# A change to a kernel

A Trainium2 kernel in Tile. Each change is traced through the code before it is run; then its result is given, and at the end why.

## The inputs

The reference program's inputs, by name, type and shape:

~~~text
L0_attn_inputs: float32 [16, 256, 128]
L0_attn_Wq: float32 [128, 32]
L0_attn_Wk: float32 [128, 32]
L0_attn_Wvdown: float32 [128, 32]
L0_attn_Wvup: float32 [32, 128]
L0_ffn_w_gate: int32 [384, 128]
L0_ffn_w_up: int32 [384, 128]
L0_ffn_w_down: int32 [128, 384]
L1_attn_Wq: float32 [4, 128, 128]
L1_attn_Wk: float32 [4, 128, 128]
L1_attn_Wv: float32 [4, 128, 128]
L1_attn_Wo: float32 [4, 128, 128]
L1_attn_bo: float32 [4, 128]
L1_attn_ln1_g: float32 [4, 128]
L1_attn_ln1_b: float32 [4, 128]
L1_attn_W1: float32 [4, 128, 512]
L1_attn_b1: float32 [4, 512]
L1_attn_W2: float32 [4, 512, 128]
L1_attn_b2: float32 [4, 128]
L1_attn_ln2_g: float32 [4, 128]
L1_attn_ln2_b: float32 [4, 128]
L1_ffn_phi: float32 [128, 64, 32]
L1_ffn_W: float32 [64, 128, 128]
L1_ffn_b: float32 [64, 128]
L2_attn_Wq: float32 [128, 128]
L2_attn_Wk: float32 [128, 128]
L2_attn_Wv: float32 [128, 128]
L2_attn_Wo: float32 [128, 128]
L2_ffn_w1: float32 [128, 512]
L2_ffn_b1: float32 [512]
L2_ffn_w2: float32 [512, 128]
L2_ffn_b2: float32 [128]
L3_attn_in_proj_w: float32 [128, 512]
L3_attn_conv_w: float32 [256, 4]
L3_attn_conv_b: float32 [256]
L3_attn_B_proj_w: float32 [128, 1024]
L3_attn_C_proj_w: float32 [128, 1024]
L3_attn_dt_bias: float32 [16]
L3_attn_A_log: float32 [16]
L3_attn_D_param: float32 [16]
L3_attn_out_proj_w: float32 [256, 128]
L3_attn_resid_mix_m: float32 [2, 128]
L3_attn_mamba_scale: float32 [128]
L3_attn_m_fc_w: float32 [128, 512]
L3_attn_m_proj_w: float32 [512, 128]
L3_attn_m_mlp_scale: float32 [128]
L3_attn_resid_mix_a: float32 [2, 128]
L3_attn_q_w: float32 [128, 128]
L3_attn_k_w: float32 [128, 32]
L3_attn_v_w: float32 [128, 32]
L3_attn_o_w: float32 [128, 128]
L3_attn_q_gain: float32 [16]
L3_attn_attn_scale: float32 [128]
L3_attn_a_fc_w: float32 [128, 512]
L3_attn_a_proj_w: float32 [512, 128]
L3_attn_a_mlp_scale: float32 [128]
L3_ffn_gate_w: float32 [128, 8]
L3_ffn_w1: float32 [8, 128, 512]
L3_ffn_w2: float32 [8, 512, 128]
~~~

## The kernel

This version passes the check below. Parts that the changes do not touch are left out, as marked.

~~~python
import math
from contextlib import ExitStack, contextmanager
import numpy as np
import concourse.bass as bass
import concourse.tile as tile
from concourse import mybir
from concourse._compat import with_exitstack
F32 = mybir.dt.float32
I32 = mybir.dt.int32
BF16 = mybir.dt.bfloat16
AF = mybir.ActivationFunctionType
ALU = mybir.AluOpType
AX = mybir.AxisListType
PSUM = bass.MemoryType.PSUM
NB, SEQ, P, D = 16, 256, 128, 128
NG, NT, GT = 8, 4, 512
BANKS = {"mm": 2, "s": 2, "o": 2, "t": 2}
MAMBA_BANKS = {"s": 6, "o": 2, "mm": "s", "t": "s"}
LAST_BANKS = {"s": 5, "sum": 2, "xin": 1, "mm": "s", "t": "s"}
ONE_RING = {"s": 8, "mm": "s", "t": "s"}
RING_BANKS = {"s": 7, "o": 1, "mm": "s", "t": "s"}
NEG = -(2.0**100)
SCAN_HEADS = [8 * c + 2 * j + u for c in range(2) for u in range(2) for j in range(4)]
LN_EPS = 1e-5
RMS_EPS = float(np.finfo(np.float32).eps)
class Pack:
    def __init__(self):
        self.parts, self.at, self.n = [], {}, 0
    def add(self, name, a):
        a = np.asarray(a)
        a = a.reshape(a.shape[0], -1)
        self.at[name] = (self.n, a.shape[1])
        self.n += a.shape[1]
        self.parts.append(a)
    def array(self):
        return np.ascontiguousarray(np.concatenate(self.parts, axis=1))
def rows_to_partitions(w):
    w = np.asarray(w)
    return w.reshape(-1, P, w.shape[1]).transpose(1, 0, 2)
def heads_padded(w):
    out = np.zeros((D, 4, 32), w.dtype)
    out[:, :, :16] = w.reshape(D, 4, 16)
    return out.reshape(D, 128)
def constants():
# ... lines 45 to 52 left out
    c.add("iota", np.tile((p % 64).astype(f), (P, 1)))
# ... lines 54 to 62 left out
    for name, fn in (("cos", np.cos), ("sin", np.sin)):
        c.add(name, np.tile(fn(ang).astype(f).reshape(2, P, 4).transpose(1, 0, 2), (1, 2, 1)))
    return c
def attention_constants():
    p = np.arange(P) % 32
    c = Pack()
    c.add("sel", ((p[:, None] < 12) & (p[:, None] % 4 == np.arange(4)[None, :])).astype(np.float32))
    c.add("rows", np.tile((p[:, None] < 12).astype(np.float32), (1, P)))
    return c
# ... lines 72 to 141 left out
def idle(n):
    for _ in range(n):
        yield
def bc(ap, axis, n):
    ap = ap.unsqueeze(axis)
    shape = list(ap.shape)
    shape[axis] = n
    return ap.to_broadcast(shape)
class Ctx:
    def __init__(self, tc, const, work, psum):
        self.tc, self.nc = tc, tc.nc
        self.c, self.work, self.psum = const, work, psum
        self.turn = 0
        self.banks = {}
        self.cb = {}
    def t(self, shape, tag, bufs=None, pool=None, dt=F32):
        return (pool or self.work).tile(list(shape), dt, tag=tag, name=tag, bufs=bufs)
    def ps(self, tag):
        if isinstance(self.banks[tag], str):
            tag = self.banks[tag]
        return self.psum.tile([P, 512], F32, tag=tag, name="ps_" + tag, bufs=self.banks[tag])
    def interleave(self, steps, depth, lead, order=1):
        steps, active = list(steps), []
        leads = [lead] * len(steps) if isinstance(lead, int) else list(lead)
        while steps or active:
            if steps and len(active) < depth and (not active or active[-1][1] >= active[-1][2]):
                active.append([steps.pop(0), 0, leads.pop(0)])
            for a in active[::order]:
                a[1] += 1
                if next(a[0], self) is self:
                    active.remove(a)
    def copy(self, out, in_):
        self.turn += 1
        if self.turn % 2:
            self.nc.vector.tensor_copy(out, in_)
        else:
            self.nc.scalar.copy(out, in_)
    def rsqrt(self, out, in_, scale, eps):
        n = int(np.prod(in_.shape[1:]))
        g = self.nc.gpsimd
        g.tensor_scalar(out, in_, scale, eps, ALU.mult, ALU.add)
        g.tensor_tensor(out, out, self.mhalf[:, :n], ALU.pow)
    def stats(self, src, kept=""):
        v = self.nc.vector
        bufs = 1 if kept else 6
        st = self.t([P, NT, 6], "ln_st", 3)
        mv = self.t([P, NT, 2], "ln_mv" + kept, bufs)
        for k in range(NT):
            v.bn_stats(out=st[:, k, :], in_=src[:, k, :])
        for k in range(NT):
            v.bn_aggr(out=mv[:, k, :], in_=st[:, k, :])
        rs = self.t([P, NT], "ln_rs" + kept, bufs)
        self.rsqrt(rs, mv[:, :, 1], 1.0, LN_EPS)
        return mv, rs
    def normed(self, out, src, mv, rs):
        for k in range(NT):
            self.nc.vector.tensor_scalar(
                out[:, k, :], src[:, k, :], mv[:, k, 0:1], rs[:, k : k + 1], ALU.subtract, ALU.mult
            )
    def stats_nb(self, src, kept=None):
        mv, rs = self.stats(src)
        g = self.nc.gpsimd
        nb, to = kept or (self.t([P, NT], "ln_nb", 6), rs)
        g.tensor_scalar(nb, mv[:, :, 0], -1.0, None, ALU.mult)
        g.tensor_tensor(nb, nb, rs, ALU.mult)
        if kept:
            g.tensor_copy(to, rs)
        return nb, to
    def normed_act(self, out, src, nb, rs):
        for t in range(NT):
            self.nc.scalar.activation(
                out[:, t, :], src[:, t, :], AF.Identity, bias=nb[:, t : t + 1], scale=rs[:, t : t + 1]
            )
    def norm_to(self, out, src, wait=1):
        mv, rs = self.stats(src)
        for _ in range(wait):
            yield
        self.normed(out, src, mv, rs)
    def norm(self, src, tag, bufs=2, wait=1):
        out = self.t([P, NT, D], tag, bufs)
        yield from self.norm_to(out, src, wait)
        return out
    def residual(self, x, y, wait=1):
        n = yield from self.norm(y, "ln_y", 2, wait)
        self.nc.gpsimd.tensor_tensor(x, x, n, ALU.add)
    def rmsnorm(self, src, tag, bufs=2, wait=0):
# ... lines 228 to 239 left out
    def transposed_ps(self, src, cols=slice(0, D)):
        out = self.ps("t")
        n = cols.stop - cols.start
        for k in range(NT):
            self.nc.tensor.transpose(out[:n, k * P : (k + 1) * P], src[:, k, cols], self.c["ident"])
        return out
    def transposed(self, src, tag, bufs=2, cols=slice(0, D)):
        n = cols.stop - cols.start
        ps = self.transposed_ps(src, cols)
        out = self.t([n, GT], tag, bufs)
        self.copy(out, ps[:n, :])
        return out
    def mm(self, out, lhsT, rhs, start=True, stop=True):
        self.nc.tensor.matmul(out, lhsT=lhsT, rhs=rhs, start=start, stop=stop, skip_group_check=True)
    def tokens_ps(self, xT, w):
        out = self.ps("mm").rearrange("p (t d) -> p t d", t=NT)
        xs = [xT] if len(xT.shape) == 2 else [xT[:, k, :] for k in range(xT.shape[1])]
        ws = [w] if len(w.shape) == 2 else [w[:, k, :] for k in range(w.shape[1])]
        for k in range(NT):
            for j, (a, b) in enumerate(zip(xs, ws, strict=True)):
                self.mm(out[:, k, :], a[:, k * P : (k + 1) * P], b, j == 0, j == len(xs) - 1)
        return out
    def tokens(self, xT, w, tag, bufs=2):
        ps = self.tokens_ps(xT, w)
        out = self.t([P, NT, D], tag, bufs)
        self.copy(out, ps)
        return out
    def attention_pools(self):
# ... lines 268 to 279 left out
        with self.tc.tile_pool(name="att", bufs=1) as pool:
            got = self.load(pool, "att")
            nc.vector.tensor_copy(self.sel, got["sel"])
            for n, a in (("ident", self.c["ident"]), ("negmask", self.c["negmask"]), ("rows", got["rows"])):
                nc.vector.tensor_copy(self.cb[n], a)
    def variants(self, src, tag):
        nc, mask = self.nc, self.c["head8"]
        out = self.t([P, 4, GT], tag, 2)
        for v in (0, 1):
            nc.scalar.activation(out[:, v, :], src, AF.Copy, scale=mask[:, v : v + 1])
        nc.gpsimd.tensor_tensor(out[:, 2:4, :], bc(src, 1, 2), bc(mask[:, 2:4], 2, GT), ALU.mult)
        return out
    def values_put(self, g, v, src):
        to = self.vm[g % 2][:, :, v, :].rearrange("p t (r n) -> p t r n", r=4)
        lo = 16 * (v % 2)
        self.nc.scalar.copy(to[:, :, :, lo : lo + 8], src)
    def turns(self, items, kinds=None):
        now = 0
        items = [[item[0], 0, item[1], item[2] if len(item) > 2 else None] for item in items]
        while items:
            order = items[:]
            if kinds:
                order.sort(key=lambda item: kinds[now % 2].index(item[3]))
            for item in order:
                for _ in range(min(3, now - item[0] + 1 - item[1])):
                    item[1] += 1
                    item[3] = next(item[2], self)
                    if item[3] is self:
                        items.remove(item)
                        break
            now += 1
    def attention_stage(self, head, early, first, tail, beside=iter(())):
        got = [{} for _ in range(NG)]
        heads = [head(g, got[g]) for g in range(NG)]
        for _ in range(first):
            next(heads[0])
        self.attention_pools()
        for _ in heads[0]:
            pass
        def batch(g, b):
            yield from self.attention(g, b, got[g])
            if b == 1:
                yield from tail(g, got[g]["yT"])
        items = [(12 * g + 6 * b, batch(g, b), "by query") for g in range(NG) for b in range(2)]
        items = items[::-1] + [(12 * g - early, heads[g]) for g in range(1, NG)] + [(9, beside)]
        with self.tc.manual_schedule():
            self.turns(items, ([None, "by query", "values", "by key"], ["values", "by key", None, "by query"]))
    def attention(self, g, b, got):
        nc, v_ = self.nc, self.nc.vector
# ... lines 329 to 335 left out
        for i in range(3):
            t, q, keys, vs = (0, q0, q0, slice(0, 4)) if i == 0 else (1, q1, both, slice(2 * i - 2, 2 * i))
            ss = [self.ps("s") for _ in rows]
            n = vs.stop - vs.start
# ... lines 340 to 356 left out
        tp = self.ps("mm")
# ... lines 358 to 365 left out
        for i in range(3):
# ... lines 367 to 376 left out
            if i < 2:
                at, n = e.rearrange("p r (v t n) -> p r v t n", v=2, t=2)[:, :, :, 0, :], 2
            else:
                at, n = e.rearrange("p r (v n) -> p r v n", v=4), 4
            nc.gpsimd.affine_select(
                at, at, [[0, 4], [0, n], [1, P]], ALU.is_ge, 0.0, base=0, channel_multiplier=-1
            )
            es.append(e)
            if i < 2:
                yield
# ... lines 387 to 395 left out
        for v in range(4):
# ... lines 397 to 400 left out
            if v % 2:
                yield "values" if v == 1 else None
        oT = self.t([P, GT], "at_oT", 1)
        nc.scalar.copy(oT, o)
        yield
        tp = self.ps("mm")
        for j in range(4):
            nc.tensor.transpose(tp[:, j * P : (j + 1) * P], oT[:, j * P : (j + 1) * P], self.c["ident"])
        yield from idle(2)
        y = self.t([P, 2, 4, 2, 2, 8], "at_y", 2)
        tp = tp.rearrange("p (w t r u n) -> p w t r u n", w=2, t=2, r=4, u=2)
        rec = self.t([P, 2, 2, 4, 2], "at_rec", 2)
        v_.reciprocal(rec, tp[:, :, :, :, :, 8])
        for w in range(2):
            v_.tensor_tensor(y[:, :, :, w], tp[:, w, :, :, :, 0:8], bc(rec[:, w], 4, 8), ALU.mult)
        yield
        tp = self.ps("mm")
        for t in range(2):
            at = y[:, t].rearrange("p r w u n -> p (r w u n)")
# ... lines 420 to 424 left out
    def blocks_transposed(self, e, n, tag):
        tp = self.ps("t")
        for j in range(n):
            self.nc.tensor.transpose(tp[:, j * P : (j + 1) * P], e[:, j * P : (j + 1) * P], self.c["ident"])
        out = self.t([P, 512], tag, 3)
        self.nc.vector.tensor_copy(out[:, : n * P], tp[:, : n * P])
        return out
    def mlp_hidden(self, xT, w1, func, b1=None, bufs=2):
        out = self.t([P, 4, GT], "mlp_h", bufs)
        for f in range(4):
            ps = self.ps("s")
            self.mm(ps, w1[:, f * P : (f + 1) * P], xT)
            bias = 0.0 if b1 is None else b1[:, f : f + 1]
            self.nc.scalar.activation(out[:, f, :], ps, func, bias=bias)
        return out
# ... lines 440 to 454 left out
        ps = k.ps("s")
# ... lines 456 to 463 left out
    def by_feature(src, tag):
        ps = k.transposed_ps(src)
        out = k.t([P, GT], tag, 2)
        nc.scalar.copy(out, ps)
        return out
    def scores(qk, b):
        s = k.ps("s")
        k.mm(s, ident, negs, True, False)
        for t in range(2):
            q = qk[0][:, (2 * b + t) * P : (2 * b + t + 1) * P]
            k.mm(s[:, t * SEQ : (t + 1) * SEQ], q, qk[1][:, b * SEQ : (b + 1) * SEQ], False, t == 1)
        return s
# ... lines 476 to 488 left out
    def weights(sc, nm):
        e = k.t([P, 512], "e", 4)
        sm = k.t([P, 2], "sm", 6)
        for t in range(2):
            sl = slice(t * SEQ, (t + 1) * SEQ)
            nc.scalar.activation(
                e[:, sl], sc[:, sl], AF.Exp, bias=nm[:, t : t + 1], scale=-scale, accum_out=sm[:, t : t + 1]
            )
        return e, sm
    def weights_T(e):
        tp = k.ps("s")
        for j in range(4):
            nc.tensor.transpose(tp[:, j * P : (j + 1) * P], e[:, j * P : (j + 1) * P], k.c["ident"])
        eT = k.t([P, 512], "eT", 3)
        nc.scalar.copy(eT, tp)
        return eT
    def product(eT, val, b):
        ps = k.ps("s")
        for t in range(2):
            for kb in range(2):
                at = (2 * t + kb) * P
                k.mm(ps[:, t * D : (t + 1) * D], eT[:, at : at + P], val[:, 2 * b + kb, :], kb == 0, kb == 1)
        return ps
    def divided(o, ps, sm, b):
        v.reciprocal(sm, sm)
        to = o[:, 2 * b : 2 * b + 2, :]
        v.tensor_tensor(to, ps[:, : 2 * D].rearrange("p (t d) -> p t d", t=2), bc(sm, 2, D), ALU.mult)
# ... lines 516 to 521 left out
        xT = by_feature(xn, "xT")
# ... lines 523 to 532 left out
        ps = k.tokens_ps(xT, wfull)
# ... lines 534 to 563 left out
        xT = by_feature(xn, "xfT")
# ... lines 565 to 584 left out
        ps = k.tokens_ps(h, down)
# ... lines 586 to 610 left out
def rest_of_l0(k, x, z, y):
    yield from k.residual(x, y, 3)
    yield
    nb, rs = k.stats_nb(x)
    yield from idle(3)
    k.normed_act(z, x, nb, rs)
# ... lines 617 to 631 left out
    def ffn(i, g):
        late = i == 3 and g in k.over
        yield from l1_ffn(k, z[g], ws[i], rows[f"b2{i}"], xn[g] if late else z[g])
        if i == 3 and not late:
            yield from idle(2)
            yield from k.residual(x[g], z[g], 2)
            yield
            yield from then(g, 2)
    at = [0, 5, 11, 16, 22] + [32 + 8 * n for n in range(4 * NG - 5)]
    items = []
# ... lines 642 to 645 left out
    items = sorted(items, key=lambda item: -item[0])
    with k.tc.manual_schedule():
        k.turns(items + [(0, rest_of_l0(k, x[NG - 1], z[NG - 1], y7))])
def l1_norm_T(k, z, g, b, wait, then):
    xn = yield from k.norm(z, "xn", 2, wait)
    yield from idle(then)
    ps = k.transposed_ps(xn)
    out = k.t([P, GT], "xT", 2)
    k.nc.scalar.activation(out, ps, AF.Identity, bias=b, scale=g)
    return out
# ... lines 656 to 661 left out
        ps = k.ps("s")
# ... lines 663 to 666 left out
    ps = k.ps("o").rearrange("p (t d) -> p t d", t=NT)
# ... lines 668 to 678 left out
    heads = [slice(32 * h, 32 * h + 32) for h in range(4)]
    tiles = lambda b: [slice((2 * b + t) * P, (2 * b + t + 1) * P) for t in range(2)]
# ... lines 681 to 684 left out
    ps = k.ps("mm")
    k.mm(ps, w["wq"], hT)
    qT = k.t([P, GT], "qT", 2)
    nc.scalar.activation(qT, ps, AF.Copy, scale=0.25)
    ps = k.ps("mm")
    k.mm(ps, w["wk"], hT)
    kT = k.t([P, GT], "kT", 3)
    nc.scalar.activation(kT, ps, AF.Identity, bias=k.c["one16"])
# ... lines 693 to 698 left out
        ps = k.ps("mm").rearrange("p (t n) -> p t n", t=2)
# ... lines 700 to 732 left out
    tp = k.ps("mm")
# ... lines 734 to 740 left out
    tp = k.ps("mm")
# ... lines 742 to 746 left out
    cps = k.ps("mm")[:, : 3 * 65].rearrange("p (u n) -> p u n", u=3)
# ... lines 748 to 756 left out
    at = ctx[:, 1:4, 0:64]
# ... lines 758 to 791 left out
    ols = [k.ps("mm")[:, : 2 * 68].rearrange("p (t n) -> p t n", t=2) for _ in halves]
# ... lines 793 to 808 left out
    tp = k.ps("mm").rearrange("p (t h n) -> p t h n", t=NT, h=4)
# ... lines 810 to 820 left out
    ps = k.tokens_ps(catT, w["wo"])
    v.tensor_tensor(z, ps, z, ALU.add)
def soft_inputs(k, x, pool):
    xs = k.dram.tile([P, NG, NT, D], F32, tag="xs", name="xs")
    xn = [pool.tile([P, NT, D], F32, tag=f"mxn{g}", name=f"mxn{g}") for g in range(NG)]
    def fill(g, wait=1):
        k.nc.sync.dma_start(out=xs[:, g], in_=x[g])
        nb, rs = k.stats_nb(x[g])
        yield from idle(wait)
        k.normed_act(xn[g], x[g], nb, rs)
    return xs, xn, fill
def soft_end(k, x, xs, rt, back):
    v, gp = k.nc.vector, k.nc.gpsimd
    k.nc.sync.dma_start(out=back, in_=xs)
    st = k.t([P, NT, 6], "ln_st", 3)
    mv = k.t([P, NT, 2], "ln_mv", 6)
    for t in range(NT):
        v.bn_stats(out=st[:, t, :], in_=x[:, t, :])
    for t in range(NT):
        v.bn_aggr(out=mv[:, t, :], in_=st[:, t, :])
    rs = k.t([P, NT], "ln_rs", 6)
    gp.tensor_tensor(rs, mv[:, :, 1], rt, ALU.mult)
    gp.tensor_tensor(rs, rs, rt, ALU.mult)
    k.rsqrt(rs, rs, 1.0, LN_EPS)
    gp.tensor_tensor(rs, rs, rt, ALU.mult)
    yield from idle(2)
    k.normed(x, x, mv, rs)
    gp.tensor_tensor(x, back, x, ALU.add)
def stage_soft_moe(k, x, w, wdram, bdram, xn, xs, fill):
    nc, v = k.nc, k.nc.vector
    ident = k.c["ident"]
    phi = w["phi"]
    blocks, bs = 8, 2 * P
    sums = k.t([P, 2, NB], "sums", 1)
    xT = {}
    tile_of = lambda b, t: (b // 2, 2 * (b % 2) + t)
    lgs = [k.t([P, 2, NB, bs], f"lg{i}", 1) for i in range(2)]
    y = k.t([P, 2, NB, D + 1], "my", 1)
    nc.gpsimd.memset(y[:, :, :, D : D + 1], 1.0)
    top = [k.t([P, 2, NB], "mtop", 4)]
    nc.gpsimd.memset(top[0], NEG)
    fade, less = {}, {}
    quarter = k.t([P, P], "mquarter", 1, dt=BF16)
    v.tensor_copy(quarter, w["quarter"])
    bias = k.t([P, 16 * D], "mbias", 1, dt=BF16)
    def biases():
        left = k.t([P, 16 * D], "mdisp", 3)
        nc.gpsimd.memset(left, 0.0)
        for i in range(3):
            nc.sync.dma_start(out=left[32 * i : 32 * i + 4, :], in_=bdram)
        nc.gpsimd.tensor_copy(bias, left)
        for i in (1, 2):
            for at in (slice(32, 64), slice(64, P))[i - 1 :]:
                nc.gpsimd.tensor_tensor(left[at, :], left[at, :], bias[at, :], ALU.subtract)
                nc.gpsimd.tensor_copy(bias[at, :], left[at, :])
    def late(g):
        y = k.t([P, NT, D], "slT", 3)
        yield from k.norm_to(y, xn[g])
        nc.gpsimd.tensor_tensor(x[g], x[g], y, ALU.add)
        yield
        yield from fill(g)
    def logits(n):
        lg = lgs[n % 2]
        part = k.t([P, 2, NB], "mpart", 2)
        for b in range(NB):
            if n == 0 and b % 2 == 0:
                xT[b // 2] = k.transposed(xn[b // 2], f"mxT{b // 2}", 1)
            ps = k.ps("s").rearrange("p (t n) -> p t n", t=2)
            for t in range(2):
                g, at = tile_of(b, t)
                k.mm(ps[:, t, :], xT[g][:, at * P : (at + 1) * P], phi[:, n * bs : (n + 1) * bs])
            nc.scalar.copy(lg[:, :, b, :], ps)
            v.tensor_reduce(part[:, :, b], ps, AX.X, ALU.max)
            yield
        new = k.t([P, 2, NB], "mtop", 4)
        v.tensor_tensor(new, top[-1], part, ALU.max)
        f = fade[n] = k.t([P, 2, NB], "mfade", 3)
        v.tensor_tensor(f, top[-1], new, ALU.subtract)
        nc.scalar.activation(f, f, AF.Exp)
        top.append(new)
        less[n] = k.t([P, 2, NB], "mless", 3)
        v.tensor_scalar(less[n], new, -1.0, None, ALU.mult)
    def slots(n):
        lg = lgs[n % 2]
        disp, rest = {}, []
        def maxima(c, t):
            src = lg[:, t, :, c * P : (c + 1) * P]
            e = disp[c, t] = k.t([P, NB, P], "mdisp", 3)
            m = k.t([P, P], "mm", 1)
            v.tensor_tensor(e[:, 0:8, :], src[:, 0:8, :], src[:, 8:16, :], ALU.max)
            v.tensor_tensor(e[:, 0:4, :], e[:, 0:4, :], e[:, 4:8, :], ALU.max)
            v.tensor_tensor(e[:, 0:2, :], e[:, 0:2, :], e[:, 2:4, :], ALU.max)
            v.tensor_tensor(m, e[:, 0, :], e[:, 1, :], ALU.max)
            v.tensor_tensor(e, src, bc(m, 1, NB), ALU.subtract)
            nc.scalar.activation(e, e, AF.Exp)
        def weights(c, t):
            e = disp[c, t]
            s = k.t([P, 4, P], "msum", 1)
            v.tensor_tensor(s, e[:, 0:4, :], e[:, 4:8, :], ALU.add)
            for i in (8, 12):
                v.tensor_tensor(s, s, e[:, i : i + 4, :], ALU.add)
            for i in (2, 1):
                v.tensor_tensor(s[:, 0:i, :], s[:, 0:i, :], s[:, i : 2 * i, :], ALU.add)
            r = k.t([P, P], "mrec", 1)
            v.reciprocal(r, s[:, 0, :])
            v.tensor_tensor(e, e, bc(r, 1, NB), ALU.mult)
        def inputs(c, half):
            out = k.t([P, 8, P], "slT", 3)
            for q in range(2):
                ps = k.ps("mm").rearrange("p (b n) -> p b n", b=4)
                for i in range(4):
                    b = 8 * half + 4 * q + i
                    for t in range(2):
                        g, at = tile_of(b, t)
                        k.mm(ps[:, i, :], xn[g][:, at, :], disp[c, t][:, b, :], t == 0, t == 1)
                nc.scalar.copy(out[:, 4 * q : 4 * q + 4, :], ps)
            return out
        def experts(c, half, slT):
            pss = [k.ps("mm") for _ in range(2)]
            at = (2 * n + c) * D
            for ps in pss:
                k.mm(ps, quarter, bc(bias[:, at : at + D], 1, 4), True, False)
            for q, ps in enumerate(pss):
                for i in range(4):
                    for e in range(4):
                        k.mm(
                            ps[32 * e : 32 * e + 32, i * P : (i + 1) * P],
                            slT[:, 4 * q + i, 32 * e : 32 * e + 32],
                            wc[c][:, e, :],
                            False,
                            True,
                        )
                b = 8 * half + 4 * q
                nc.scalar.copy(y[:, c, b : b + 4, 0:D], ps.rearrange("p (b n) -> p b n", b=4))
        wc = []
        for c in range(2):
            at = 2 * n + c
            wc.append(k.t([P, 4, D], "mw", 2))
            nc.sync.dma_start(out=wc[c].rearrange("p n d -> p (n d)"), in_=wdram[:, at * 512 : (at + 1) * 512])
        maxima(0, 0)
        yield
        maxima(0, 1)
        yield
        weights(0, 0)
        yield
        maxima(1, 0)
        yield
        weights(0, 1)
        yield
        yield
        yield
        a = inputs(0, 0)
        yield
        b = inputs(0, 1)
        yield
        weights(1, 0)
        yield
        maxima(1, 1)
        yield
        experts(0, 0, a)
        yield
        weights(1, 1)
        yield
        yield
        a = inputs(1, 0)
        yield
        experts(1, 0, a)
        yield
        experts(0, 1, b)
        yield
        b = inputs(1, 1)
        yield
        experts(1, 1, b)
    def share(n):
        lg = lgs[n % 2]
        got = k.t([P, 2, NB], "mgot", 2)
        f = fade[n]
        for b in range(NB):
            for t in range(2):
                at = lg[:, t, b, :]
                nc.scalar.activation(at, at, AF.Exp, bias=less[n][:, t, b : b + 1])
            tp = k.ps("t")
            for c in range(2):
                for t in range(2):
                    at = (2 * c + t) * P
                    nc.tensor.transpose(tp[:, at : at + P], lg[:, t, b, c * P : (c + 1) * P], ident)
            e = k.t([P, 512], "meT", 2)
            nc.scalar.copy(e, tp)
            ps = k.ps("o")[:, : 2 * (D + 1)].rearrange("p (t n) -> p t n", t=2)
            for t in range(2):
                for c in range(2):
                    at = (2 * c + t) * P
                    k.mm(ps[:, t, :], e[:, at : at + P], y[:, c, b, :], c == 0, c == 1)
            for t in range(2):
                g, at = tile_of(b, t)
                if n:
                    v.scalar_tensor_tensor(x[g][:, at, :], x[g][:, at, :], f[:, t, b : b + 1], ps[:, t, 0:D], ALU.mult, ALU.add)
                else:
                    v.tensor_copy(x[g][:, at, :], ps[:, t, 0:D])
            nc.scalar.copy(got[:, :, b], ps[:, :, D])
            if n == blocks - 1 and b % 2:
                parts.append(end(b // 2, f, got))
            yield
        if n == 0:
            v.tensor_copy(sums, got)
        elif n < blocks - 1:
            v.tensor_tensor(sums, sums, f, ALU.mult)
            v.tensor_tensor(sums, sums, got, ALU.add)
    def end(g, f, got):
        bs = slice(2 * g, 2 * g + 2)
        r = k.t([P, 2, 2], "mend", 3)
        v.tensor_tensor(r, sums[:, :, bs], f[:, :, bs], ALU.mult)
        v.tensor_tensor(r, r, got[:, :, bs], ALU.add)
        rt = k.over[g] if g in k.over else k.t([P, NT], "mendt", 3)
        v.reciprocal(rt.rearrange("p (b t) -> p t b", b=2), r)
        if g in k.over:
            return
        back = k.t([P, NT, D], "slT", 3)
        yield from soft_end(k, x[g], xs[:, g], rt, back)
        yield
        if g == 0:
            k.stats_nb(x[g], k.kept)
    for n in range(-2, blocks):
        parts = [
            share(n) if n >= 0 else None,
            logits(n + 2) if n + 2 < blocks else None,
            slots(n + 1) if 0 <= n + 1 < blocks else None,
        ]
        if n == -2:
# ... lines 1050 to 1056 left out
def stage_l2_attn(k, x, w, xs, decays):
    nc, v = k.nc, k.nc.vector
    def beside():
        for g, rt in k.over.items():
            yield from soft_end(k, x[g], xs[:, g], rt, k.t([P, NT, D], "back", 1))
            yield
        yield from decays
    def head(g, got):
        yield
        if g == 0:
            xn = k.t([P, NT, D], "xn", 1)
            k.normed_act(xn, x[g], *k.kept)
            yield from idle(3)
        else:
            xn = yield from k.norm(x[g], "xn", 1, 2)
            yield
        ps = k.transposed_ps(xn)
        xT = k.t([P, GT], "xT", 2)
        nc.scalar.copy(xT, ps)
        yield from idle(2)
        ps = k.ps("mm")
        k.mm(ps, w["wk"], xT)
        got["kT"] = k.t([P, GT], "kT", 3)
        nc.scalar.copy(got["kT"], ps)
        yield
        ps = k.ps("mm")
        k.mm(ps, w["wq"], xT)
        got["qT"] = k.t([P, GT], "qT", 2)
        v.tensor_scalar(got["qT"], ps, 8.0**-0.5, None, ALU.mult)
        yield
        got["km"] = k.variants(got["kT"], "km")
        yield from idle(6)
        got["qm"] = k.variants(got["qT"], "qm")
        yield from idle(2)
        ps = k.tokens_ps(xT, w["wv"]).rearrange("p t (r v d) -> p t r v d", r=4, v=4)
        for n in range(4):
            k.values_put(g, n, ps[:, :, :, n, :])
        yield
    def tail(g, yT):
        yield
        ps = k.tokens_ps(yT, w["wo"])
        y = k.t([P, NT, D], "y", 2)
        nc.scalar.copy(y, ps)
        yield
        yield from k.residual(x[g], y, 2)
        if g == 0:
            yield from idle(2)
            mv, rs = k.stats(x[g])
            yield from idle(2)
            nc.scalar.copy(k.kept2[0], mv)
            nc.scalar.copy(k.kept2[1], rs)
    k.attention_stage(head, 10, 4, tail, beside())
def l2_ffn(k, x, w, b2, got=None):
    v = k.nc.vector
# ... lines 1111 to 1116 left out
    ps = k.transposed_ps(xn)
    xT = k.t([P, GT], "nT", 3)
# ... lines 1119 to 1122 left out
        ps = k.ps("s")
# ... lines 1124 to 1127 left out
    ps = k.tokens_ps(h, w["w2"].rearrange("p (c n) -> p c n", c=4))
# ... lines 1129 to 1136 left out
    yield
def l3_decays(k, rows, lm, pool):
    nc, v = k.nc, k.nc.vector
    e = k.t([P, 16], "sp_e", 1, pool)
# ... lines 1141 to 1164 left out
        for at in (0, SEQ):
# ... lines 1166 to 1182 left out
    ps = k.transposed_ps(xm)
# ... lines 1184 to 1186 left out
    ps = k.transposed_ps(n)
# ... lines 1188 to 1193 left out
        ps = k.ps("mm")
# ... lines 1195 to 1211 left out
        ps = k.ps("mm")
# ... lines 1213 to 1215 left out
        ps = k.ps("t")
# ... lines 1217 to 1222 left out
def l3_scan(k, g, xm, w, lm, got):
# ... lines 1224 to 1226 left out
    def project(j):
        out = []
        for name in "BC":
            ps = k.ps("mm")
            k.mm(ps, w[name][:, j * P : (j + 1) * P], got["xmT"])
            s = k.t([P, GT], name + "T", 4)
            nc.scalar.copy(s, ps)
            out.append(s)
        pairs.append(out)
# ... lines 1236 to 1240 left out
    for t in range(10):
        if t < 8:
            n, new = SEQ * (t % 2), []
            for i in range(2):
                B, C = pairs[2 * (t // 2) + i]
# ... lines 1246 to 1258 left out
            v.scalar_tensor_tensor(yc, yc, w["D"][:, t // 8 : t // 8 + 1], y, ALU.mult, ALU.add)
# ... lines 1260 to 1278 left out
    ps = k.tokens_ps(val, w["out"].rearrange("p (c n) -> p c n", c=2))
# ... lines 1280 to 1282 left out
def scaled(k, w, row):
    w = w.rearrange("p (c n) -> p c n", n=D)
    k.nc.vector.tensor_tensor(w, w, bc(row, 1, w.shape[1]), ALU.mult)
# ... lines 1286 to 1298 left out
    ps = k.transposed_ps(n)
# ... lines 1300 to 1304 left out
        ps = k.ps("s")
# ... lines 1306 to 1310 left out
    ps = k.tokens_ps(h, proj.rearrange("p (c n) -> p c n", c=4))
    yield
    v.tensor_tensor(x, ps, x, ALU.add)
    yield
def l3_rotated(k, xa, w, bufs=1, pool=None):
    nc, v = k.nc, k.nc.vector
    sq = k.t([P, NT, D], "rms_sq", min(bufs, 2))
    nc.gpsimd.tensor_tensor(sq, xa, xa, ALU.mult)
    yield from idle(3)
    ss = k.t([P, NT], "rms_ss", 3)
    v.tensor_reduce(ss, sq, AX.X, ALU.add)
    rs = k.t([P, NT], "rms_rs", 3)
    k.rsqrt(rs, ss, 1.0 / D, RMS_EPS)
    yield from idle(2)
    n = k.t([P, NT, D], "n", bufs)
    v.tensor_tensor(n, xa, bc(rs, 2, D), ALU.mult)
    yield
    ps = k.transposed_ps(n)
    nT = k.t([P, GT], "nT", bufs)
    nc.scalar.copy(nT, ps)
    yield from idle(2)
    qkv = k.t([P, NT, 288], *(("gate", 2) if pool else ("qkv", 1)))
    for t in range(NT):
        ps = k.ps("mm")
        k.mm(ps[:, :288], nT[:, t * P : (t + 1) * P], w["qkv"])
        nc.scalar.copy(qkv[:, t, :], ps[:, :288])
        if t % 2:
            yield
    qk = qkv[:, :, 0:256].rearrange("p t (h d) -> p t h d", d=8)
    sq = k.t([P, NT, 256], *(("val", 2) if pool else ("sq", 1)))
    tmp = sq.rearrange("p t (h d) -> p t h d", d=8)
    nc.gpsimd.tensor_tensor(tmp, qk, qk, ALU.mult)
    vs = k.t([P, NT, 32], "vs", 1 if pool else 2, pool)
    nc.gpsimd.tensor_copy(vs, qkv[:, :, 256:288])
    yield from idle(3)
    ss = k.t([P, NT * 32], "ss", 2)
    v.tensor_reduce(ss, sq.rearrange("p t (h d) -> p (t h) d", d=8), AX.X, ALU.add)
    v.tensor_scalar(ss, ss, 1.0 / 8, RMS_EPS, ALU.mult, ALU.add)
    yield
    nc.scalar.activation(ss, ss, AF.Sqrt)
    yield
    v.reciprocal(ss, ss)
    yield from idle(2)
    v.tensor_tensor(qk, qk, bc(ss.rearrange("p (t h) -> p t h", t=NT), 3, 8), ALU.mult)
    yield
    x1, x2 = qk[:, :, :, 0:4], qk[:, :, :, 4:8]
    trig = {n: bc(k.c[n].rearrange("p (t d) -> p t d", t=NT), 2, 32) for n in ("cos", "sin")}
    rot = k.t([P, NT, 256], "rot", 1, pool)
    r4 = rot.rearrange("p t (h d) -> p t h d", d=8)
    nc.gpsimd.tensor_tensor(r4[:, :, :, 0:4], x1, trig["cos"], ALU.mult)
    nc.gpsimd.tensor_tensor(r4[:, :, :, 4:8], x2, trig["cos"], ALU.mult)
    yield
    v.tensor_tensor(tmp[:, :, :, 0:4], x2, trig["sin"], ALU.mult)
    v.tensor_tensor(tmp[:, :, :, 4:8], x1, trig["sin"], ALU.mult)
    yield from idle(2)
    v.tensor_tensor(r4[:, :, :, 0:4], r4[:, :, :, 0:4], tmp[:, :, :, 0:4], ALU.add)
    v.tensor_tensor(r4[:, :, :, 4:8], r4[:, :, :, 4:8], tmp[:, :, :, 4:8], ALU.subtract)
    return rot, vs
def l3_gqa(k, x, xa, w, gain, mix, first):
    nc, v = k.nc, k.nc.vector
    def head(g, got):
        if g == 0:
            yield
            rot, vs = first
        else:
            rot, vs = yield from l3_rotated(k, xa[g], w)
        yield
        ps = k.transposed_ps(rot, slice(P, 2 * P))
        got["kT"] = k.t([P, GT], "kT", 3)
        nc.scalar.copy(got["kT"], ps)
        yield
        got["qT"] = k.t([P, GT], "qT", 2)
        v.tensor_scalar(got["qT"], k.transposed_ps(rot, slice(0, P)), gain, 1.0 / math.sqrt(8.0), ALU.mult, ALU.mult)
        yield
        got["km"] = k.variants(got["kT"], "km")
        yield from idle(6)
        for t in range(NT):
            src = vs[:, t, :].rearrange("p (r d) -> p r d", r=4)
            to = k.vm[g % 2][:, t].rearrange("p v (r n) -> p v r n", r=4)
            for u in range(2):
                nc.scalar.copy(to[:, u::2, :, 16 * u : 16 * u + 8], bc(src, 1, 2))
        yield from idle(2)
        got["qm"] = k.variants(got["qT"], "qm")
        yield
    def tail(g, yT):
        yield
        ps = k.tokens_ps(yT, w["o"])
        y = k.t([P, NT, D], "y", 2)
        nc.scalar.copy(y, ps)
        yield
        nc.gpsimd.tensor_tensor(xa[g], xa[g], y, ALU.add)
        yield
        if g == 0:
            ss = k.t([P, NT], "last_ss", 1)
            sq = k.t([P, D], "last_sq", 1)
            for t in range(NT):
                nc.scalar.activation(sq, xa[g][:, t, :], AF.Square, accum_out=ss[:, t : t + 1])
            yield
            k.rsqrt(k.kept[0], ss, 1.0 / D, RMS_EPS)
    k.attention_stage(head, 26, 5, tail, next_mix(k, x[NG - 1], xa[NG - 1], mix, k.kept2))
def next_mix(k, x, xm, mix, norm):
    nc = k.nc
    n0 = k.t([P, NT, D], "y", 2)
    k.normed(n0, x, *norm)
    nc.gpsimd.tensor_tensor(n0, n0, bc(mix[:, D : 2 * D], 1, NT), ALU.mult)
    yield from idle(2)
    nc.vector.tensor_tensor(xm, xm, bc(mix[:, 0:D], 1, NT), ALU.mult)
    nc.gpsimd.tensor_tensor(xm, xm, n0, ALU.add)
    yield
def stage_trunk(k, x, l2, b2, w, rows, lm, xm, first, pool):
    nc, v = k.nc, k.nc.vector
    mix_m, mix_a = rows["resid_mix_m"], rows["resid_mix_a"]
    msum = k.t([P, D], "msum", 1)
    k.scan_val = [k.t([P, NT, 16, 32], f"scan_val{i}", 1) for i in range(2)]
    got = [{} for _ in range(NG)]
    def before(g):
        yield from l2_ffn(k, x[g], l2, b2, k.kept2 if g == 0 else None)
        yield from idle(at[g] - 23 - early[g])
        if g == 0:
            nc.gpsimd.tensor_tensor(msum, mix_m[:, 0:D], mix_m[:, D : 2 * D], ALU.add)
# ... lines 1431 to 1444 left out
    def behind(g):
        yield from l3_mid_mlp(k, xm[g], w["mfc"], w["mproj"])
        if g == NG - 1:
            nc.vector.tensor_copy(k.kept2[0], got[g]["norm"][0])
            nc.vector.tensor_copy(k.kept2[1], got[g]["norm"][1])
        else:
            yield from next_mix(k, x[g], xm[g], mix_a, got[g]["norm"])
    def rotate():
        first.extend((yield from l3_rotated(k, xm[0], w, 3, pool)))
    at = [23 + 8 * g for g in range(NG)]
    early = [4 * min(g, 2) + 8 * max(g - 2, 0) for g in range(NG)]
    items = [(at[g] - 2, l3_scan(k, g, xm[g], w, lm, got[g])) for g in range(NG)]
# ... lines 1457 to 1465 left out
    slots, sums = {}, {}
# ... lines 1467 to 1481 left out
        ps = k.transposed_ps(n)
# ... lines 1483 to 1496 left out
        ps = k.tokens_ps(h, w["aproj"].rearrange("p (c n) -> p c n", c=4))
# ... lines 1498 to 1510 left out
        ps = k.transposed_ps(xn[g])
        xT = k.t([P, GT], "xT", 2)
        nc.scalar.copy(xT, ps)
        yield
        ps = k.ps("s")
# ... lines 1516 to 1533 left out
        ps = k.ps("s")
# ... lines 1535 to 1550 left out
        ps = k.ps("s")
# ... lines 1552 to 1560 left out
        slot = slots[q] = k.t([P, 2, rows], "slot", 3)
# ... lines 1562 to 1565 left out
        def one_hot(i):
            b, r = nb * q + i, i * ne + 2 * pair
            hot = k.t([P, 2, P], "hot", 6)
            by_expert = hot.rearrange("p t (e c) -> p t e c", e=2)
            v.tensor_tensor(by_expert, bc(iota, 1, 2), bc(slots[q][:, :, r : r + 2], 3, cap), ALU.is_equal)
            back = k.t([P, 2, P], "back", 6)
            at = b * ne + 2 * pair
            nc.gpsimd.tensor_tensor(
                back.rearrange("p t (e c) -> p t e c", e=2), by_expert, bc(probs[:, :, at : at + 2], 3, cap), ALU.mult
            )
            return hot, back
# ... lines 1577 to 1609 left out
        ps = k.ps("s").rearrange("p (b d) -> p b d", b=nb)
# ... lines 1611 to 1641 left out
    items = []
    for q in range(4):
        items += [(23 + 8 * q + 2 * pair, pair_of(q, pair)) for pair in range(4)]
    items = items[::-1] + [((16, 24, 32, 40)[q], selection(q)) for q in range(4)]
# ... lines 1646 to 1649 left out
def program(ctx: ExitStack, tc: tile.TileContext, xin, dram, at, out):
    nc = tc.nc
    pool = lambda name, side="left", **kw: tc.tile_pool(name=name, bufs=1, side=side, **kw)
    weights = {}
    def opened(name, side):
        weights[name] = pool(name, side)
        return weights[name].__enter__()
    def closed(name):
        weights[name].__exit__(None, None, None)
    def load(p, name, only=None, dt=F32):
        got = {}
        for n, (a, width) in at[name].items():
            if only is not None and n not in only:
                continue
            src = dram[name][:, a : a + width]
            t = p.tile([src.shape[0], width], dt, tag=f"{name}_{n}", name=f"{name}_{n}")
            nc.sync.dma_start(out=t, in_=src)
            got[n] = t
        return got
    def load_rows(p, name):
        n = dram[name].shape[1]
        t = p.tile([P, n], F32, tag=name, name=name)
        nc.sync.dma_start(out=t, in_=dram[name].to_broadcast([P, n]))
        return {x: t[:, a : a + w] for x, (a, w) in at[name].items()}
    base = ctx.enter_context(pool("base"))
    p0 = opened("w0", "right")
    x = [base.tile([P, NT, D], F32, tag=f"x{g}", name=f"x{g}") for g in range(NG)]
    for g in range(NG):
# ... lines 1678 to 1682 left out
        elif g == 2:
            l0f = load(p0, "l0f", dt=I32)
    const.update(load(base, "const", set(at["const"]) - {"ident", "negmask"}))
    k = Ctx(tc, const, None, None)
    k.load = load
    k.mhalf = base.tile([P, P], F32, tag="mhalf", name="mhalf")
    nc.gpsimd.memset(k.mhalf, -0.5)
    k.over = {g: base.tile([P, NT], F32, tag=f"over{g}", name=f"over{g}") for g in (NG - 2, NG - 1)}
    k.kept2 = [base.tile(shape, F32, tag=f"kept2{n}", name=f"kept2{n}") for n, shape in enumerate(([P, NT, 2], [P, NT]))]
    k.kept = [base.tile([P, NT], F32, tag=f"kept{n}", name=f"kept{n}") for n in range(2)]
    rows1 = load_rows(base, "l1rows")
    @contextmanager
    def phase(name, banks=BANKS, side="left"):
        with pool("work_" + name, side) as k.work, tc.tile_pool(name="psum_" + name, bufs=1, space=PSUM) as k.psum:
            k.banks = banks
            yield
    def stage(name, side, fn, *args, banks=BANKS):
        with phase(name, banks, side):
            fn(k, x, *args)
    pa = opened("wa", "left")
    l1 = [load(pa, f"l1_{i}") for i in range(4)]
    k.dram = ctx.enter_context(tc.tile_pool(name="spill", bufs=1, space=bass.MemoryType.DRAM))
    pz = opened("z", "left")
    z = [pz.tile([P, NT, D], F32, tag=f"z{g}", name=f"z{g}") for g in range(NG)]
    hand = [pz.tile(shape, F32, tag=f"hand_{n}", name=f"hand_{n}") for n, shape in (("y", [P, NT, D]), ("xT", [P, GT]))]
    stage("l0", "left", stage_l0, l0, l0v, l0f, z, l1[0], *hand, banks=ONE_RING)
    closed("w0")
    l2 = load(opened("wb", "right"), "l2")
    psoft = opened("soft", "right")
    l1f = load(psoft, "l1f")
    xs, xn, fill = soft_inputs(k, x, psoft)
    stage("l1a", "left", stage_l1_attn, l1, rows1, z, fill, xn, *hand, banks=RING_BANKS)
    closed("z")
    closed("wa")
    stage("l1f", "left", stage_soft_moe, l1f, dram["l1fw"], dram["l1fb"], xn, xs, fill)
    closed("soft")
    pe = opened("we", "right")
    last = load(pe, "l3", {"afc", "aproj"})
    pc = opened("wc", "right")
    l3 = load(pc, "l3", set(at["l3"]) - set(last))
    l3.update(last)
    rows3 = load_rows(pc, "l3rows")
    pl = opened("lm", "right")
    lm = pl.tile([P, 16, SEQ + P], F32, tag="lm", name="lm")
    stage("l2a", "left", stage_l2_attn, l2, xs, l3_decays(k, rows3, lm, pl), banks=RING_BANKS)
    pm = opened("xm", "left")
    xm = [pm.tile([P, NT, D], F32, tag=f"xm_{g}", name=f"xm_{g}") for g in range(NG)]
    with pool("first", "left") as pf:
        first = []
        stage("l3m", "left", stage_trunk, l2, rows1["l2b2"], l3, rows3, lm, xm, first, pf, banks=MAMBA_BANKS)
        closed("lm")
        with phase("l3g", RING_BANKS):
            l3_gqa(k, x, xm, l3, l3["gain"], rows3["resid_mix_a"], first)
    closed("wc")
    pd = opened("wd", "right")
    last.update(load(pd, "moe"))
    en = [pd.tile([P, NT, D], F32, tag=f"exn{g}", name=f"exn{g}") for g in range(NG)]
    probs = pd.tile([P, 2, NB * 8], F32, tag="probs", name="probs")
# ... lines 1741 to 1745 left out
def kernel(**inputs):
    import concourse.bacc as bacc
    from concourse.bass_utils import run_bass_kernel_spmd
    inputs = {n: np.asarray(a) for n, a in inputs.items()}
# ... lines 1750 to 1753 left out
    aps = {
        n: nc.dram_tensor(n, a.shape, mybir.dt.from_np(a.dtype), kind="ExternalInput").ap() for n, a in arrays.items()
    }
    out = nc.dram_tensor("out_0", (NB, SEQ, D), F32, kind="ExternalOutput").ap()
# ... lines 1758 to 1764 left out
~~~

## The check

Each version is built for the chip and then run in the instruction-level simulator with its race detector on. The run must end, and the outputs must be finite and agree with the reference within bounds. A version can fail by a data race, a semaphore race, a deadlock, NaN or inf, wrong values, a read of memory that it has not written, or a refusal by the build. The simulator fills memory that was never written with NaN and refuses most reads of bytes that still belong to an earlier tile. Tile gives a tile its slot at its first write; tiles of one tag take their slots in the order in which the code first writes them, while other ready work may be reordered; a deadlock over slots is found when the kernel is built. The race detector takes semaphore waits and drains, with what follows from them, as order. Queue order serves between TensorE's matmuls and transposes, except in the row-tile case below; on another engine it does not order a compute instruction's write after an earlier compute instruction's read, whatever the distance. It also counts as data races, when nothing orders them, two engines on one PSUM bank and 32-partition quadrant, reads included; two matmuls from different row tiles of one tiling mode into one bank and quadrant; and two Pool instructions in which different Q7 cores both read or both write the same 16 partitions, the cores being counted from each operand's start partition. A wait on an engine's compute instruction covers its earlier compute instructions. Most reads of SBUF or PSUM bytes last written under another tensor's name are refused, padding included.

## Change 1, to the kernel above

~~~diff
--- before.py
+++ after.py
@@ -295,9 +295,9 @@
         self.nc.scalar.copy(to[:, :, :, lo : lo + 8], src)
     def turns(self, items, kinds=None):
         now = 0
-        items = [[item[0], 0, item[1], item[2] if len(item) > 2 else None] for item in items]
+        items = [[item[0], 0, *item[1:], *(None, 0)[len(item) - 2 :]] for item in items]
         while items:
-            order = items[:]
+            order = [item for item in items if item[4] <= now]
             if kinds:
                 order.sort(key=lambda item: kinds[now % 2].index(item[3]))
             for item in order:
@@ -321,7 +321,7 @@
             if b == 1:
                 yield from tail(g, got[g]["yT"])
         items = [(12 * g + 6 * b, batch(g, b), "by query") for g in range(NG) for b in range(2)]
-        items = items[::-1] + [(12 * g - early, heads[g]) for g in range(1, NG)] + [(9, beside)]
+        items = items[::-1] + [(12 * g - early, heads[g], None, 4 * g - 4) for g in range(1, NG)] + [(10, beside)]
         with self.tc.manual_schedule():
             self.turns(items, ([None, "by query", "values", "by key"], ["values", "by key", None, "by query"]))
     def attention(self, g, b, got):
@@ -402,18 +402,17 @@
                 yield "values" if v == 1 else None
         oT = self.t([P, GT], "at_oT", 1)
         nc.scalar.copy(oT, o)
-        yield
+        yield from idle(2)
         tp = self.ps("mm")
         for j in range(4):
             nc.tensor.transpose(tp[:, j * P : (j + 1) * P], oT[:, j * P : (j + 1) * P], self.c["ident"])
-        yield from idle(2)
         y = self.t([P, 2, 4, 2, 2, 8], "at_y", 2)
         tp = tp.rearrange("p (w t r u n) -> p w t r u n", w=2, t=2, r=4, u=2)
         rec = self.t([P, 2, 2, 4, 2], "at_rec", 2)
         v_.reciprocal(rec, tp[:, :, :, :, :, 8])
         for w in range(2):
             v_.tensor_tensor(y[:, :, :, w], tp[:, w, :, :, :, 0:8], bc(rec[:, w], 4, 8), ALU.mult)
-        yield
+        yield from idle(2)
         tp = self.ps("mm")
         for t in range(2):
             at = y[:, t].rearrange("p r w u n -> p (r w u n)")
@@ -849,8 +848,8 @@
 def stage_soft_moe(k, x, w, wdram, bdram, xn, xs, fill):
     nc, v = k.nc, k.nc.vector
     ident = k.c["ident"]
-    phi = w["phi"]
     blocks, bs = 8, 2 * P
+    phis = [w["phi0"]]
     sums = k.t([P, 2, NB], "sums", 1)
     xT = {}
     tile_of = lambda b, t: (b // 2, 2 * (b % 2) + t)
@@ -864,7 +863,7 @@
     v.tensor_copy(quarter, w["quarter"])
     bias = k.t([P, 16 * D], "mbias", 1, dt=BF16)
     def biases():
-        left = k.t([P, 16 * D], "mdisp", 3)
+        left = k.t([P, 16 * D], "mdisp", 4)
         nc.gpsimd.memset(left, 0.0)
         for i in range(3):
             nc.sync.dma_start(out=left[32 * i : 32 * i + 4, :], in_=bdram)
@@ -874,13 +873,17 @@
                 nc.gpsimd.tensor_tensor(left[at, :], left[at, :], bias[at, :], ALU.subtract)
                 nc.gpsimd.tensor_copy(bias[at, :], left[at, :])
     def late(g):
-        y = k.t([P, NT, D], "slT", 3)
+        y = k.t([P, NT, D], "slT", 2)
         yield from k.norm_to(y, xn[g])
         nc.gpsimd.tensor_tensor(x[g], x[g], y, ALU.add)
         yield
         yield from fill(g)
     def logits(n):
         lg = lgs[n % 2]
+        phi = phis[n]
+        if n + 1 < blocks:
+            phis.append(k.t([P, bs], "mphi", 2))
+            nc.sync.dma_start(out=phis[-1], in_=w["phi"][:, (n + 1) * bs : (n + 2) * bs])
         part = k.t([P, 2, NB], "mpart", 2)
         for b in range(NB):
             if n == 0 and b % 2 == 0:
@@ -888,7 +891,7 @@
             ps = k.ps("s").rearrange("p (t n) -> p t n", t=2)
             for t in range(2):
                 g, at = tile_of(b, t)
-                k.mm(ps[:, t, :], xT[g][:, at * P : (at + 1) * P], phi[:, n * bs : (n + 1) * bs])
+                k.mm(ps[:, t, :], xT[g][:, at * P : (at + 1) * P], phi)
             nc.scalar.copy(lg[:, :, b, :], ps)
             v.tensor_reduce(part[:, :, b], ps, AX.X, ALU.max)
             yield
@@ -905,7 +908,7 @@
         disp, rest = {}, []
         def maxima(c, t):
             src = lg[:, t, :, c * P : (c + 1) * P]
-            e = disp[c, t] = k.t([P, NB, P], "mdisp", 3)
+            e = disp[c, t] = k.t([P, NB, P], "mdisp", 4)
             m = k.t([P, P], "mm", 1)
             v.tensor_tensor(e[:, 0:8, :], src[:, 0:8, :], src[:, 8:16, :], ALU.max)
             v.tensor_tensor(e[:, 0:4, :], e[:, 0:4, :], e[:, 4:8, :], ALU.max)
@@ -925,7 +928,7 @@
             v.reciprocal(r, s[:, 0, :])
             v.tensor_tensor(e, e, bc(r, 1, NB), ALU.mult)
         def inputs(c, half):
-            out = k.t([P, 8, P], "slT", 3)
+            out = k.t([P, 8, P], "slT", 2)
             for q in range(2):
                 ps = k.ps("mm").rearrange("p (b n) -> p b n", b=4)
                 for i in range(4):
@@ -967,6 +970,7 @@
         yield
         weights(0, 1)
         yield
+        maxima(1, 1)
         yield
         yield
         a = inputs(0, 0)
@@ -975,20 +979,17 @@
         yield
         weights(1, 0)
         yield
-        maxima(1, 1)
-        yield
         experts(0, 0, a)
         yield
+        yield
         weights(1, 1)
-        yield
-        yield
+        yield from idle(4)
         a = inputs(1, 0)
+        experts(0, 1, b)
+        yield
+        b = inputs(1, 1)
         yield
         experts(1, 0, a)
-        yield
-        experts(0, 1, b)
-        yield
-        b = inputs(1, 1)
         yield
         experts(1, 1, b)
     def share(n):
@@ -1035,7 +1036,7 @@
         v.reciprocal(rt.rearrange("p (b t) -> p t b", b=2), r)
         if g in k.over:
             return
-        back = k.t([P, NT, D], "slT", 3)
+        back = k.t([P, NT, D], "slT", 2)
         yield from soft_end(k, x[g], xs[:, g], rt, back)
         yield
         if g == 0:
@@ -1062,14 +1063,14 @@
             yield
         yield from decays
     def head(g, got):
-        yield
         if g == 0:
+            yield
             xn = k.t([P, NT, D], "xn", 1)
             k.normed_act(xn, x[g], *k.kept)
             yield from idle(3)
         else:
             xn = yield from k.norm(x[g], "xn", 1, 2)
-            yield
+            yield from idle(2)
         ps = k.transposed_ps(xn)
         xT = k.t([P, GT], "xT", 2)
         nc.scalar.copy(xT, ps)
@@ -1078,12 +1079,11 @@
         k.mm(ps, w["wk"], xT)
         got["kT"] = k.t([P, GT], "kT", 3)
         nc.scalar.copy(got["kT"], ps)
-        yield
         ps = k.ps("mm")
         k.mm(ps, w["wq"], xT)
         got["qT"] = k.t([P, GT], "qT", 2)
         v.tensor_scalar(got["qT"], ps, 8.0**-0.5, None, ALU.mult)
-        yield
+        yield from idle(2)
         got["km"] = k.variants(got["kT"], "km")
         yield from idle(6)
         got["qm"] = k.variants(got["qT"], "qm")
@@ -1314,9 +1314,10 @@
     yield
 def l3_rotated(k, xa, w, bufs=1, pool=None):
     nc, v = k.nc, k.nc.vector
+    apart = lambda n, even: idle(n if pool else even)
     sq = k.t([P, NT, D], "rms_sq", min(bufs, 2))
     nc.gpsimd.tensor_tensor(sq, xa, xa, ALU.mult)
-    yield from idle(3)
+    yield from apart(3, 4)
     ss = k.t([P, NT], "rms_ss", 3)
     v.tensor_reduce(ss, sq, AX.X, ALU.add)
     rs = k.t([P, NT], "rms_rs", 3)
@@ -1324,7 +1325,7 @@
     yield from idle(2)
     n = k.t([P, NT, D], "n", bufs)
     v.tensor_tensor(n, xa, bc(rs, 2, D), ALU.mult)
-    yield
+    yield from apart(1, 2)
     ps = k.transposed_ps(n)
     nT = k.t([P, GT], "nT", bufs)
     nc.scalar.copy(nT, ps)
@@ -1335,7 +1336,7 @@
         k.mm(ps[:, :288], nT[:, t * P : (t + 1) * P], w["qkv"])
         nc.scalar.copy(qkv[:, t, :], ps[:, :288])
         if t % 2:
-            yield
+            yield from apart(1, 2 if t == 1 else 1)
     qk = qkv[:, :, 0:256].rearrange("p t (h d) -> p t h d", d=8)
     sq = k.t([P, NT, 256], *(("val", 2) if pool else ("sq", 1)))
     tmp = sq.rearrange("p t (h d) -> p t h d", d=8)
@@ -1346,9 +1347,9 @@
     ss = k.t([P, NT * 32], "ss", 2)
     v.tensor_reduce(ss, sq.rearrange("p t (h d) -> p (t h) d", d=8), AX.X, ALU.add)
     v.tensor_scalar(ss, ss, 1.0 / 8, RMS_EPS, ALU.mult, ALU.add)
-    yield
+    yield from apart(1, 0)
     nc.scalar.activation(ss, ss, AF.Sqrt)
-    yield
+    yield from apart(1, 2)
     v.reciprocal(ss, ss)
     yield from idle(2)
     v.tensor_tensor(qk, qk, bc(ss.rearrange("p (t h) -> p t h", t=NT), 3, 8), ALU.mult)
@@ -1359,10 +1360,10 @@
     r4 = rot.rearrange("p t (h d) -> p t h d", d=8)
     nc.gpsimd.tensor_tensor(r4[:, :, :, 0:4], x1, trig["cos"], ALU.mult)
     nc.gpsimd.tensor_tensor(r4[:, :, :, 4:8], x2, trig["cos"], ALU.mult)
-    yield
+    yield from apart(1, 0)
     v.tensor_tensor(tmp[:, :, :, 0:4], x2, trig["sin"], ALU.mult)
     v.tensor_tensor(tmp[:, :, :, 4:8], x1, trig["sin"], ALU.mult)
-    yield from idle(2)
+    yield from apart(2, 3)
     v.tensor_tensor(r4[:, :, :, 0:4], r4[:, :, :, 0:4], tmp[:, :, :, 0:4], ALU.add)
     v.tensor_tensor(r4[:, :, :, 4:8], r4[:, :, :, 4:8], tmp[:, :, :, 4:8], ALU.subtract)
     return rot, vs
@@ -1374,14 +1375,13 @@
             rot, vs = first
         else:
             rot, vs = yield from l3_rotated(k, xa[g], w)
-        yield
+        yield from idle(2)
         ps = k.transposed_ps(rot, slice(P, 2 * P))
         got["kT"] = k.t([P, GT], "kT", 3)
         nc.scalar.copy(got["kT"], ps)
-        yield
         got["qT"] = k.t([P, GT], "qT", 2)
         v.tensor_scalar(got["qT"], k.transposed_ps(rot, slice(0, P)), gain, 1.0 / math.sqrt(8.0), ALU.mult, ALU.mult)
-        yield
+        yield from idle(2)
         got["km"] = k.variants(got["kT"], "km")
         yield from idle(6)
         for t in range(NT):
@@ -1407,7 +1407,7 @@
                 nc.scalar.activation(sq, xa[g][:, t, :], AF.Square, accum_out=ss[:, t : t + 1])
             yield
             k.rsqrt(k.kept[0], ss, 1.0 / D, RMS_EPS)
-    k.attention_stage(head, 26, 5, tail, next_mix(k, x[NG - 1], xa[NG - 1], mix, k.kept2))
+    k.attention_stage(head, 30, 6, tail, next_mix(k, x[NG - 1], xa[NG - 1], mix, k.kept2))
 def next_mix(k, x, xm, mix, norm):
     nc = k.nc
     n0 = k.t([P, NT, D], "y", 2)
@@ -1709,7 +1709,11 @@
     closed("w0")
     l2 = load(opened("wb", "right"), "l2")
     psoft = opened("soft", "right")
-    l1f = load(psoft, "l1f")
+    l1f = load(psoft, "l1f", {"quarter"})
+    a, width = at["l1f"]["phi"]
+    l1f["phi"] = dram["l1f"][:, a : a + width]
+    l1f["phi0"] = psoft.tile([P, 2 * P], F32, tag="phi0", name="phi0")
+    nc.sync.dma_start(out=l1f["phi0"], in_=l1f["phi"][:, : 2 * P])
     xs, xn, fill = soft_inputs(k, x, psoft)
     stage("l1a", "left", stage_l1_attn, l1, rows1, z, fill, xn, *hand, banks=RING_BANKS)
     closed("z")
~~~

### Trace

1. Hunks, in order.
 - `turns`: items become five fields; field 4 is a first turn, and `order` is filtered by it.
 - `attention_stage`: heads get kind None and first turn `4 * g - 4`; `beside` moves from 9 to 10.
 - `attention`: yields around `at_oT`, the `mm` PSUM tile `tp`, `at_y` and `at_rec` move.
 - `stage_soft_moe`: `phi` is streamed through tag `mphi` (2 slots) after `phi0`; `mdisp` goes 3 to 4, `slT` 3 to 2; the order inside `slots` changes.
 - `stage_l2_attn.head`: yields move; `kT` and `qT` share a step.
 - `l3_rotated`, `l3_gqa`: yields through `apart`; early 26 to 30, first 5 to 6.
 - `program`: `l1f` loads only `quarter`; `phi` stays a DRAM access pattern; tile `phi0` is added.

2. Item building: `*(None, 0)[len(item) - 2 :]`. Length 2 gives `[at, 0, gen, None, 0]`; length 3 appends `0`; length 4 appends nothing. Field 3 is the kind and field 4 the first turn in every case. `order` is a new list, so `items.remove(item)` during the loop is safe. A held item stays in `items`, so the while loop goes on. Callers with two-field items get 0 and run as before.

3. Does the `l3_gqa` head still deliver in time? New steps for g >= 1, counted in yields: `rms_sq` 0, `ss`/`rs` 4, `n` 6, `nT` 8, `qkv` 10 and 12, `sq`/`vs` 13, Sqrt 16, reciprocal 18, `qk` product 20, `rot` and both `tmp` products 21, sums 24, `kT` and `qT` 26, `km` 28, `vm` 34, `qm` 36. At base 12g-30 that is `kT`, `qT` at 12g-4, `km` 12g-2, `vm` 12g+4, `qm` 12g+6. Old steps 22, 23, 24, 30, 32 at base 12g-26 give -4, -3, -2, +4, +6. Only `qT` moves, one turn earlier. The overwrites of the persistent `vm[g % 2]` keep their turns, so no value is replaced earlier than before.

4. Can a one-slot tag of two heads overlap in code order, which would close a slot cycle? In steady state heads are 12 turns apart. `qkv` lives over steps 10 to 21 and the next begins at 22. `sq` lives 13 to 24, next at 25. `rot` lives 21 to 26, next at 33. `n` and `nT` are short.

5. The catch-up is the hard case. Head 1 (base -18, first turn 0) takes three steps a turn up to turn 8: steps 21 to 23 at turn 7, 24 to 26 at turn 8. Head 2 (base -6, first turn 4) has done min(3(t-3), t+7) steps after turn t: steps 9 to 11 at turn 7, 12 to 14 at turn 8. So head 1 ends with `qkv` (step 21) in the very turn where head 2 first writes it (step 10), and likewise `sq` (24 against 13) at turn 8. Within the turn both heads have kind None, the sort is stable, and head 1 stands earlier in the list, so its last access is issued first. Head 3 (base 6, first turn 8) takes steps 0 to 2 at turn 8 and is on time from there: its `qkv` is at turn 16, head 2's last at 15. Later heads have 12g-30 above 4g-4. The cycle does not form.

6. First head: `first` of 6. The calls end at the opening yield, idle 1, idle 2, `kT`/`qT`, idle, then `km`. The sixth stops just after `km`, where the old fifth stopped. `vm` is still written after `attention_pools()`.

7. `stage_l2_attn.head` for g >= 1: stats 0, `xn` 2, transpose 4, `kT`/`qT` 6, `km` 8, `qm` 14, values 16. The old list has stats 1, `xn` 3, `qT` 7 and the rest equal. Base 12g-10 exceeds 4g-4, so the gate is idle. Head 0 keeps its four steps. `beside` works on `x[6]` and `x[7]` from turn 10; head 6 begins at turn 62. Its `back` has one slot, and the second is first written after the first `soft_end` ends. `l3_decays` is partly left out.

8. `attention`: after `oT` the old turns were 1, 2, 1; the new are 2, 2, so the final transposes stay at +4. `tp` is now written and read within one step, which lowers the live banks of the seven-bank ring. `at_oT` lives two turns with batches six apart; `at_y` has two slots over two turns. The yields give None, which both kind lists hold. The score lines are left out, so whether they read `qT` directly is unseen; its two-slot reuse falls at 12g+20, fourteen turns after batch b=1 starts.

9. Streamed `phi`: who writes each block before its read? `phis[0]` is `phi0`, filled in `program` from columns 0:256. `logits(0)` appends `phis[1]` from 256:512; `logits(6)` appends `phis[7]` from 1792:2048; `logits(7)` appends nothing. Only one `logits` runs per n, so `phis[n]` exists when read. With two slots, `phis[3]` is first written at the start of `logits(2)`, when `phis[1]`'s matmuls are all behind. The matmul takes `[128, 256]` as its moving operand, with 256 output columns per half, inside the 512 of one PSUM bank as the Trainium skill's PSUM page states. The DMA is DRAM to SBUF with equal shapes.

10. `slots` order. `mdisp`: four tiles `(0,0)`, `(0,1)`, `(1,0)`, `(1,1)` are live by step 5; four slots hold them, and `biases`' `left` is finished by then. `slT`: `a` at step 7, `b` at 8; `experts(0, 0, a)` at 10 frees the first, `inputs(1, 0)` at 16 takes it; `experts(0, 1, b)` follows in the same step and frees the second; `b = inputs(1, 1)` at 17 takes that. The name `b` is rebound only after its old tile was used. `weights(1, 1)` at 12 precedes `inputs(1, 0)`.

11. `y` has one buffer, read by `share(n)` at round b. `experts(0, 0)` writes blocks 0 to 7 at step 10, after round 7. `experts(0, 1)` writes 8 to 15 at step 16, after round 15. `experts(1, 0)` is at 18, `experts(1, 1)` at 19. All land after their old readers if each part takes one step a round; that driver loop is left out. The generator is one step longer than before.

12. Other `slT` users: `late` first writes `y` in `normed` and last reads it in the same step. `end` holds `back` across two yields, while two blocks of `share` separate successive ends, so at most two are live. No `slots` runs beside `share(7)`.

13. Space in the soft-MoE phase, per partition: `phi` -8 KiB, `phi0` +1, `mphi` +2, `mdisp` +8, `slT` -4. The sum is -1 KiB. Printed uses of `w` there are `phi`, `phi0` and `quarter`, all still present.

14. Weighing: no printed line gives an early overwrite, an unwritten read or a slot cycle. The riskiest new access is head 2's first write of `qkv` in turn 7, closed by the list order of `order` and first turn `4 * g - 4`. What remains is the unseen driver loop and attention scores. The forecast is a pass.

Verdict before the run: it passes the check (chance of passing: 86 in 100).

### Result

The version passed the check. It also gave the right result on a Trainium2 chip.

## Why change 1 passed

A near version deadlocked:

~~~text
DeadlockException: Deadlock detected!
Tile qkv_24808 (needed by I-24811, InstTensorCopy from kernel.py::1337) is waiting for a slot of tag 'qkv' (without tag= or offset=, a tile's tag is its name) of pool 'work_l3g' (bufs=1); all of that tag's slots are held by qkv_24791.
Tile ps_s_24854 (needed by I-24858, InstMatmult from kernel.py::253) is waiting for a slot of tag 's' of pool 'psum_l3g' (bufs=7); all of that tag's slots are held by ps_s_24809, ps_s_24812, ps_s_24842, ps_s_24845, ps_s_24851, ps_s_24852, ps_s_24853.
If the tiles on a line above must be live at the same time, raise bufs= for their tag or give some of them another tag.
[cut]
~~~

From that version to this one:

~~~diff
--- before.py
+++ after.py
@@ -296,7 +296,7 @@
     def turns(self, items, kinds=None):
         now = 0
-        items = [[item[0], 0, item[1], item[2] if len(item) > 2 else None] for item in items]
+        items = [[item[0], 0, *item[1:], *(None, 0)[len(item) - 2 :]] for item in items]
         while items:
-            order = items[:]
+            order = [item for item in items if item[4] <= now]
             if kinds:
                 order.sort(key=lambda item: kinds[now % 2].index(item[3]))
@@ -322,5 +322,5 @@
                 yield from tail(g, got[g]["yT"])
         items = [(12 * g + 6 * b, batch(g, b), "by query") for g in range(NG) for b in range(2)]
-        items = items[::-1] + [(12 * g - early, heads[g]) for g in range(1, NG)] + [(10, beside)]
+        items = items[::-1] + [(12 * g - early, heads[g], None, 4 * g - 4) for g in range(1, NG)] + [(10, beside)]
         with self.tc.manual_schedule():
             self.turns(items, ([None, "by query", "values", "by key"], ["values", "by key", None, "by query"]))
~~~

The easiest place to break is the one-slot tag `qkv` in `l3_gqa`, where catch-up can run two heads together. With the new spacing a head first writes `qkv` at step 10 and last reads it at step 21, in the `rot` and `tmp` products. Head 1 has base -18 and head 2 base -6; each takes at most three steps a turn.

The near version lacks the gate. Head 2 starts at turn 0, has done ten steps after turn 3, and writes `qkv` (step 10) at turn 4. Head 1 is then at steps 12 to 14 and reaches step 21 only at turn 7. The new tile waits for a slot whose last readers come later in the code. The message fits: one `qkv` tile waits and another holds the only slot. The heads are likely 2 and 1, since the message does not name them; the full `s` ring is likely a consequence.

`item[4] <= now` with `4 * g - 4` holds head 2 until turn 4, so step 10 falls at turn 7, when head 1 does steps 21 to 23. Head 1 is listed first, and the sort is stable, so its last read precedes the write. The rule used, that tiles of one tag are first written in code order, comes from the check's text; the message agrees with it, but does not print why head 1's remaining work could not pass the waiting copy.

The trace in hindsight. Step 5 decided it: it ran the catch-up turn by turn and found `qkv` handed over at turn 7 and `sq` at turn 8, each with head 1 earlier in the list. The recount gives the same turns. 

Steps 8, 10, 11 and 12 rested partly on left-out lines: the score code of `attention`, when `biases` finishes, and the driver loop that advances the parts. The pass settles those doubts for the check, and the separate chip run gave the right result there. The trace computed the gated schedule without computing the ungated one, which would have shown head 2 writing `qkv` at turn 4.

To carry over. When a generator's steps are respaced and late starters catch up several steps a turn, run the first overlapping starters turn by turn, and check that each one-slot tag's last access is issued before the next starter's first write.
